# A change to a kernel

A Trainium2 kernel in raw Bass. Each change is traced through the code before it is run; then its result is given, and at the end why.

## The inputs

From the reference program:

~~~python
kernel_name = 'mk_adj_preln_d1_adj_256_b18c82'
_drawn_inputs = setup_inputs
def setup_inputs(seed: int = 0):
    np.random.seed(seed)
    _w = jnp.asarray
    def _rec_inputs():
        import jax
        import jax.numpy as jnp
        _gk = jax.random.key(seed)
        x = -0.000929 + 1 * jax.random.normal(jax.random.fold_in(_gk, 1), (8192, 256), jnp.float32)
        _w = (1.0 + jnp.arange(8192, dtype=jnp.float32)) ** -0.5
        _w = _w / _w.mean()
        _pij = jnp.clip(0.00195312 * _w[:, None] * _w[None, :], 0.0, 1.0)
        _a = jax.random.uniform(jax.random.fold_in(_gk, 2), (8192, 8192)) < _pij
        _a = jnp.logical_or(_a, jnp.eye(8192, dtype=bool))
        _af = _a.astype(jnp.float32)
        _af = _af * jax.random.uniform(jax.random.fold_in(_gk, 3), (8192, 8192), jnp.float32, 0.05, 1)
        adj = _af
        return x, adj
    x, adj = _rec_inputs()
    def _L0_gnn_setup():
        import jax, jax.numpy as jnp
        import numpy as np
        N = 4096
        IN = 256
        H = 8
        D = 32
        ALPHA = 0.2
        key = jax.random.key(seed)
        ks = jax.random.split(key, 9)
        xav = lambda k, sh: jax.random.normal(k, sh, jnp.float32) * np.float32(np.sqrt(2.0 / (sh[0] + sh[-1])))
        return {'x': jax.random.normal(ks[0], (N, IN), jnp.float32), 'adj_matrix': jax.random.uniform(ks[1], (N, N), jnp.float32), 'W': xav(ks[2], (H * D, IN)), 'We': xav(ks[3], (H, 1)), 'be': jnp.zeros((H,), jnp.float32), 'a_src': xav(ks[4], (H, D)), 'a_dst': xav(ks[5], (H, D)), 'Wr': xav(ks[6], (H * D, IN)), 'br': jnp.zeros((H * D,), jnp.float32)}
    _L0_gnn_all = _L0_gnn_setup()
    _L0_gnn_in = {k: v for k, v in _L0_gnn_all.items() if k in ('W', 'We', 'be', 'a_src', 'a_dst', 'Wr', 'br', )}
    del _L0_gnn_all
    return {
        "x": x,
        "adj": adj,
        "L0_gnn_W": _L0_gnn_in["W"],
        "L0_gnn_We": _L0_gnn_in["We"],
        "L0_gnn_be": _L0_gnn_in["be"],
        "L0_gnn_a_src": _L0_gnn_in["a_src"],
        "L0_gnn_a_dst": _L0_gnn_in["a_dst"],
        "L0_gnn_Wr": _L0_gnn_in["Wr"],
        "L0_gnn_br": _L0_gnn_in["br"],
    }
def setup_inputs(seed=0):
    import zlib
    import numpy as np
    out = dict(_drawn_inputs(seed))
    spreads = {'L0_gnn_be': (0.0, 2.0), 'L0_gnn_br': (0.0, 0.1)}
    factors = {'L0_gnn_We': 2.95, 'L0_gnn_a_src': 2.996}
    for name, (base, spread) in spreads.items():
        noise = np.random.default_rng([zlib.crc32(name.encode()), seed]).standard_normal(out[name].shape)
        drawn = base * np.exp(spread * noise) if base else spread * noise
        out[name] = jnp.asarray(drawn.astype(out[name].dtype))
    for name, factor in factors.items():
        out[name] = (out[name] * factor).astype(out[name].dtype)
    return out
~~~

## The kernel

This version passes the check below. Parts that the changes do not touch are left out, as marked.

~~~python
from contextlib import ExitStack
import numpy as np
import concourse.bass as bass
from concourse import mybir
ALU = mybir.AluOpType
ACT = mybir.ActivationFunctionType
F32 = mybir.dt.float32
U32 = mybir.dt.uint32
I32 = mybir.dt.int32
AX_X = mybir.AxisListType.X
P = 128
N = 8192
IN = 256
H = 8
D = 32
HD = H * D
TILES = N // P
UNITS = TILES // 2
ROW = HD + H
ALPHA = 0.2
EPS = 1e-5
NEG = -1e30
# ... lines 23 to 33 stand in the diff
        bounds.append(max(bounds[-1] + 8, int(round(N * (s / n) ** 2))))
    return bounds
def gat_kernel(nc, x, adj, W, We, be, a_src, a_dst, Wr, br, out):
    table = nc.dram_tensor("table", (N + PAD, ROW), F32, kind="Internal").ap()
# ... lines 38 to 43 stand in the diff
            return ctx.enter_context(nc.semaphore(name))
        banks = ctx.enter_context(nc.psum_tensor("banks", [P, 8, 512], F32))
        ps_hnT = banks[:, 0:2, :].rearrange("p u (b n) -> p u b n", b=2)
        ps_hd = banks[:, 2:6, 0:ROW + H].rearrange("p (u b) n -> p u b n", u=2)
        ps_dst = banks[:, 2:6, 384:512].rearrange("p (u b) n -> p u b n", u=2)
        ps_res = banks[:, 6:8, :].rearrange("p u (b n) -> p u b n", b=2)
# ... lines 50 to 56 stand in the diff
        w_all = sb("w_all", [P, 2, 528])
        eps = sb("eps", [P, 1])
# ... lines 59 to 86 stand in the diff
        rsum = sb("rsum", [P, H])
        rinv = sb("rinv", [P, H])
        res_sb = sb("res_sb", [P, 2, HD])
        out_sb = sb("out_sb", [P, 2, HD])
        gflat = gath[:, :, :].rearrange("p k r -> p (k r)")
        at = [0]
# ... lines 93 to 108 left out
        assert at[0] <= GSLOTS * ROW
        bias_m = gflat[:, 0:N]
        dst_bc = gflat[:, N:2 * N]
# ... lines 112 to 141 stand in the diff
        @block.sync
        def _(sp):
            sp.dma_start(w_sb, W.rearrange("(q p) n -> p q n", p=P)).then_inc(S["w_in"], 16)
            sp.dma_start(wr_sb, Wr.rearrange("(q p) n -> p q n", p=P)).then_inc(S["w_in"], 16)
            sp.dma_start(brow[:, :], br.rearrange("(a n) -> a n", a=1)).then_inc(S["small_in"], 16)
            sp.dma_start(be_all[:, :], be.partition_broadcast(P)).then_inc(S["small_in"], 16)
            sp.dma_start(we_all[:, :], We.rearrange("h a -> (h a)").partition_broadcast(P)).then_inc(S["small_in"], 16)
            sp.wait_ge(S["blk_zero"], 1)
            for q in range(2):
                for r in range(4):
                    h = 4 * q + r
                    for o, a in ((0, a_dst), (H, a_src)):
                        sp.dma_start(a_blk[D * r:D * r + D, q, o + h:o + h + 1],
                                     a[h, :].rearrange("(d a) -> d a", a=1)).then_inc(S["blk_in"], 16)
            with sp.Fori(0, UNITS // 4) as i:
                for q in range(4):
# ... lines 158 to 187 stand in the diff
                    sp.dma_start(dres[:, :], resid[bass.ts(t, P), :]).then_inc(S["d_res"], 16)
                    with sp.Fori(0, H // 2) as hp:
                        for b in range(2):
                            g = n * H + hp * 2 + b
# ... lines 192 to 202 stand in the diff
            pool.memset(eps[:, :], EPS).then_inc(S["eps_set"], 1)
            pool.memset(a_blk, 0.0).then_inc(S["blk_zero"], 1)
            pool.memset(flags[:, :], 1.0).then_inc(S["flag_init"], 1)
            for n, base in seg_base.items():
                bounds = segments(n)
                for s in range(n):
                    last = pool.memset(base[:, 8 * s:8 * s + 8], float(bounds[s] + PAD))
            last.then_inc(S["base_set"], 1)
            pool.wait_ge(S["ones_set"], 1)
            pool.affine_select(out=ident[:, :], in_=ones[:, :], compare_op=ALU.is_equal, fill=0.0,
                               base=0, pattern=[[-1, P]], channel_multiplier=1).then_inc(S["ident_set"], 1)
            with pool.Fori(0, UNITS // 2) as i:
                for q in range(2):
                    u = 2 * i + q
                    pool.wait_ge(S["hd_copied"], u + 1)
                    pool.dma_start(by_unit(table[PAD:, :], u), hd_sb[:, q, :, 0:ROW]).then_inc(S[f"hd_out{q}"], 16)
# ... lines 219 to 225 left out
                    pool.wait_ge(S[f"{q}{b}"], 16 * (UNITS // 2))
            pool.memset(gflat, 0.0).then_inc(S["gath_zero"], 1)
# ... lines 228 to 262 stand in the diff
            for c in range(2):
                dve.wait_ge(S["wt_done"], c + 1)
                v.tensor_copy(w_all[:, c, 0:HD], ps_w[:, 0:HD])
                v.tensor_copy(w_all[:, c, 272:528], ps_w[:, HD:2 * HD])
                v.tensor_copy(w_all[:, c, HD:HD + 16], ps_w2[:, 0:16]).then_inc(S["wt_copied"], 1)
            dve.sem_inc(S["x_free"], 4)
            dve.wait_ge(S["small_in"], 48)
            def normalize(u, q):
                i = u // 4 if isinstance(u, int) else u >> 2
                dve.wait_ge(S[f"x_in{q}"], 16 * i + 16)
                for b in range(2):
                    last = v.bn_stats(stat[:, q, b, :], x_sb[:, q, b, :])
                last.then_inc(S["bn_done"], 1)
                hold(dve, S["bn_done"], u + 1)
                for b in range(2):
                    last = v.bn_aggr(mv[:, q, b, :], stat[:, q, b, :])
# ... lines 279 to 284 left out
                for b in range(2):
                    last = v.tensor_scalar(hn[:, q % 2, b, :], x_sb[:, q, b, :], mv[:, q, b, 0:1],
                                           rstd[:, q, b:b + 1], ALU.subtract, ALU.mult)
                last.then_inc(S["hn_done"], 1)
            def add_biases(u, q):
# ... lines 290 to 299 left out
                dve.sem_inc(S["x_free"], 1)
# ... lines 301 to 308 left out
            for u in range(UNITS - 2, UNITS):
                add_biases(u, u % 4)
# ... lines 311 to 342 stand in the diff
                vb = val8[:, 0:VN].bitcast(U32)
                v.scalar_tensor_tensor(out=key_lo[:, 0:VN], in0=vb, scalar=LOW, in1=idx8[:, 0:VN],
# ... lines 345 to 410 stand in the diff
                                ).then_inc(S["z_ready"], 1)
                dve.wait_ge(S["exped"], c + 1)
                v.tensor_reduce(rsum[:, :], prob[:, 0:K * H].rearrange("p (k h) -> p h k", h=H), AX_X, ALU.add
                                ).then_inc(S["summed_p"], 1)
                dve.wait_ge(S["summed_p"], c + 1)
                v.reciprocal(rinv[:, :], rsum[:, :]).then_inc(S["recip"], 1)
                dve.wait_ge(S["recip"], c + 1)
                prv = prob[:, 0:K * H].rearrange("p (k h) -> p k h", h=H)
# ... lines 419 to 454 stand in the diff
                    hold(dve, S["d_mask"], n + 1)
                    def finish(g, h, b):
# ... lines 457 to 463 stand in the diff
                    def scores(g, h, b):
                        dve.wait_ge(S["d_dst"], g * 16 + 16)
                        dve.wait_ge(S["d_pv"], g + 1)
                        v.scalar_tensor_tensor(out=u_sb[b], in0=a_t, scalar=we_all[:, bass.ds(h, 1)], in1=dst_bc,
                                               op0=ALU.mult, op1=ALU.add).then_inc(S["d_u1"], 1)
                        hold(dve, S["d_u1"], g + 2)
                        v.tensor_tensor_reduce(u_sb[b], u_sb[b], bias_m, 1.0, -3e38, ALU.add, ALU.max,
                                               umax[:, b:b + 1]).then_inc(S["d_u2"], 1)
                        dve.wait_ge(S["d_u2"], g + 1)
                        v.tensor_tensor(ushift[:, b:b + 1], umax[:, b:b + 1],
                                        s_all[:, bass.ds(t, 1), bass.ds(h, 1)].rearrange("p a h -> p (a h)"),
                                        ALU.add).then_inc(S["d_m1"], 1)
                        dve.wait_ge(S["d_m1"], g + 1)
# ... lines 477 to 499 left out
                    leak(G + 7, 7, 1)
# ... lines 501 to 506 stand in the diff
            act.wait_ge(S["eps_set"], 1)
# ... lines 508 to 513 left out
            def copies(u, q):
                act.wait_ge(S["proj_done"], u + 1)
                if not isinstance(u, int) or u >= 2:
                    half = u // 2 if isinstance(u, int) else u >> 1
                    act.wait_ge(S[f"hd_out{q % 2}"], half * 16)
# ... lines 519 to 539 left out
            for b in range(2):
# ... lines 541 to 583 stand in the diff
                        s.activation(u_sb[b], u_sb[b], ACT.Identity,
                                     bias=s_all[:, bass.ds(t, 1), bass.ds(h, 1)].rearrange("p a h -> p (a h)")
                                     ).then_inc(S["d_src"], 1)
                    def head(g, h, b, last):
                        act.wait_ge(S["d_leak"], g + 1)
                        s.activation(u_sb[b], u_sb[b], ACT.Exp, bias=nmax[:, b:b + 1],
                                     accum_out=uden[:, b:b + 1]).then_inc(S["d_exp"], 1)
                        for q in range(16):
                            if q == 10 and not last:
                                add_source(g + 1, h + 1, 1 - b)
# ... lines 594 to 599 stand in the diff
                        for b in range(2):
                            head(G + hp * 2 + b, hp * 2 + b, b, False)
# ... lines 602 to 604 left out
                    act.dma_start(out[bass.ts(t, P), :], dout[:, :]).then_inc(S["d_out"], 16)
# ... lines 606 to 611 stand in the diff
            pe.wait_ge(S["ident_set"], 1)
            pe.wait_ge(S["w_in"], 32)
            pe.wait_ge(S["blk_in"], 16 * 16)
            for c in range(2):
# ... lines 616 to 620 left out
                for q in range(2):
                    last = m.matmul(ps_w2[:, 0:16], w_sb[:, q, c * P:(c + 1) * P], a_blk[:, q, :],
# ... lines 623 to 626 left out
            def turn(u, q):
                pe.wait_ge(S["hn_done"], u + 1)
                for b in range(2):
                    for c in range(2):
                        last = m.transpose(ps_hnT[:, q % 2, b, c * P:(c + 1) * P],
                                           hn[:, q % 2, b, c * P:(c + 1) * P], ident[:, :])
                last.then_inc(S["hnT_ps"], 1)
            def maps(u, q):
# ... lines 635 to 639 left out
                for b in range(2):
# ... lines 641 to 649 left out
                    last = m.matmul(ps_res[:, q, b, :], ones[0:1, :], brow[:, :], start=False, stop=True)
                last.then_inc(S["proj_done"], 1)
# ... lines 652 to 655 left out
            with pe.Fori(1, UNITS // 4) as i:
                for q in range(4):
# ... lines 658 to 676 stand in the diff
            m.matmul(ps_flag_row[0:1, 0:TILES], flagT[:, :], ident[0:TILES, 0:TILES], start=True, stop=True
                     ).then_inc(S["fl_row"], 1)
            pe.sem_inc(S["d_pv"], 2)
# ... lines 680 to 701 stand in the diff
                                for r in range(4):
                                    last = m.transpose(ps_pt[:, q % 2, r * P:(r + 1) * P],
                                                       u_sb[b][:, (4 * q + r) * P:(4 * q + r + 1) * P], ident[:, :])
                                last.then_inc(S["d_tr"], 1)
                                if q:
                                    weighted(q - 1)
# ... lines 708 to 714 stand in the diff
    import numpy as _np
# ... lines 716 to 720 left out
    for name in _INS:
        a = _np.ascontiguousarray(inputs[name])
        arrays[f"in_{name}_dram"] = a
        args.append(nc.dram_tensor(f"in_{name}_dram", a.shape, _mybir.dt.from_np(a.dtype), kind="ExternalInput").ap())
    for i, (shape, dtype) in enumerate(_OUTS):
        dt = _mybir.dt.from_np(_np.dtype(dtype))
        args.append(nc.dram_tensor(f"out_{i}_dram", shape, dt, kind="ExternalOutput").ap())
# ... lines 728 to 731 left out
~~~

## The check

Each version is built for the chip and then run in the instruction-level simulator with its race detector on. The run must end, and the outputs must be finite and agree with the reference within bounds. A version can fail by a data race, a semaphore race, a deadlock, NaN or inf, wrong values, a read of memory that it has not written, or a refusal by the build. The simulator fills memory that was never written with NaN and refuses most reads of bytes that still belong to an earlier tile. The race detector takes semaphore waits and drains, with what follows from them, as order. Queue order serves between TensorE's matmuls and transposes, except in the row-tile case below; on another engine it does not order a compute instruction's write after an earlier compute instruction's read, whatever the distance. It also counts as data races, when nothing orders them, two engines on one PSUM bank and 32-partition quadrant, reads included; two matmuls from different row tiles of one tiling mode into one bank and quadrant; and two Pool instructions in which different Q7 cores both read or both write the same 16 partitions, the cores being counted from each operand's start partition. A wait on an engine's compute instruction covers its earlier compute instructions. Most reads of SBUF or PSUM bytes last written under another tensor's name are refused, padding included.

## Change 1, to the kernel above

~~~diff
--- before.py
+++ after.py
@@ -23,11 +23,34 @@
 PAD = 64
 JBITS = 17
 LOW = (1 << JBITS) - 1
-GSLOTS = 96
-FIRST = 2
-PHASES = [(2, 4, 64, 48), (4, 8, 56, 48), (8, 16, 40, 24), (16, 32, 32, 16), (32, 64, 24, 16)]
-KMAX = max(p[2] for p in PHASES)
+GSLOTS = 94
+FIRST = 1
+PHASES = [(1, 2, 75, 96), (2, 3, 63, 48), (3, 4, 60, 48), (4, 5, 52, 48), (5, 6, 46, 48), (6, 7, 44, 48),
+          (7, 8, 42, 48), (8, 16, 38, 24), (16, 24, 31, 16), (24, 32, 28, 16), (32, 56, 23, 16), (56, 64, 21, 16)]
+KMAX = 8 * (max(p[2] for p in PHASES) // 8 + 1)
 VMAX = 8 * max(p[3] for p in PHASES)
+ACT_SLOTS = 8
+GROUP = 8
+class Phase:
+    def __init__(self, spec, landed):
+        self.t0, self.t1, self.K, self.segs = spec
+        self.n = self.t1 - self.t0
+        self.c0 = self.t0 - FIRST
+        self.rounds = self.K // 8 + 1
+        self.single = self.K > GSLOTS // 2
+        self.landed = landed
+        self.loop = self.n > 1
+    def slot0(self, b):
+        return 0 if self.single else b * (GSLOTS // 2)
+def plan():
+    landed, phases = [0, 0], []
+    for spec in PHASES:
+        ph = Phase(spec, list(landed))
+        assert ph.n == 1 or ph.n % 2 == 0
+        for c in range(ph.c0, ph.c0 + ph.n):
+            landed[c % 2] += 16 * ph.K
+        phases.append(ph)
+    return phases
 def segments(n):
     bounds = [0]
     for s in range(1, n + 1):
@@ -38,6 +61,7 @@
     resid = nc.dram_tensor("resid", (N, HD), F32, kind="Internal").ap()
     dst_rows = nc.dram_tensor("dst_rows", (H, N), F32, kind="Internal").ap()
     with ExitStack() as ctx:
+        phases = plan()
         def sb(name, shape, dt=F32):
             return ctx.enter_context(nc.sbuf_tensor(name, shape, dt))
         def sem(name):
@@ -50,7 +74,8 @@
         ps_w, ps_w2 = banks[:, 6, :], banks[:, 7, :]
         ps_sum = banks[:, 0:2, 0:HD]
         ps_pt = banks[:, 2:4, :]
-        ps_out = banks[:, 4:6, 0:D]
+        ps_acc = banks[0:D, 4:6, 0:P]
+        ps_out = banks[:, 4:6, 256:256 + D]
         ps_flag, ps_flag_row = banks[:, 6, :], banks[:, 7, :]
         ident = sb("ident", [P, P])
         ones = sb("ones", [P, P])
@@ -59,28 +84,24 @@
         brow = sb("brow", [1, HD])
         be_all = sb("be_all", [P, H])
         we_all = sb("we_all", [P, H])
-        seg_base = {n: sb(f"seg_base{n}", [P, n * 8]) for n in sorted({p[3] for p in PHASES})}
+        seg_base = {n: sb(f"seg_base{n}", [P, n * 8]) for n in sorted({ph.segs for ph in phases})}
         s_all = sb("s_all", [P, TILES, H])
         flags = sb("flags", [P, TILES])
         flagT = sb("flagT", [TILES, 1])
         flag_row = sb("flag_row", [1, TILES], I32)
+        group_row = sb("group_row", [1, TILES // GROUP], I32)
         adj_sb = sb("adj_sb", [P, 2, N])
         gath = sb("gath", [P, GSLOTS, ROW])
-        val8 = sb("val8", [P, VMAX])
-        idx8 = sb("idx8", [P, VMAX], U32)
-        jpad = sb("jpad", [P, VMAX], U32)
-        key_lo = sb("key_lo", [P, VMAX], U32)
-        key_hi = sb("key_hi", [P, VMAX], U32)
-        slot_lo = sb("slot_lo", [P, KMAX], U32)
-        slot_hi = sb("slot_hi", [P, KMAX], U32)
-        jcol = sb("jcol", [P, KMAX], U32)
-        far = sb("far", [P, KMAX])
+        work = sb("work", [P, 5 * VMAX + 4 * KMAX])
+        val8, idx8, jpad, key_lo, key_hi = (work[:, i * VMAX:(i + 1) * VMAX] for i in range(5))
+        idx8, jpad, key_lo, key_hi = (w.bitcast(U32) for w in (idx8, jpad, key_lo, key_hi))
+        slot_lo, slot_hi, jcol, far = (work[:, 5 * VMAX + i * KMAX:5 * VMAX + (i + 1) * KMAX] for i in range(4))
+        slot_lo, slot_hi, jcol = (w.bitcast(U32) for w in (slot_lo, slot_hi, jcol))
         offs = sb("offs", [P, 2, KMAX], U32)
-        aval = sb("aval", [P, KMAX], U32)
+        aval = sb("aval", [P, 2, KMAX], U32)
         ahi = sb("ahi", [P, KMAX], U32)
-        off_mask = sb("off_mask", [P, KMAX])
+        off_mask = sb("off_mask", [P, 2, KMAX])
         pre = sb("pre", [P, 2, KMAX * H])
-        z = sb("z", [P, KMAX * H])
         prob = sb("prob", [P, KMAX * H])
         flag8 = sb("flag8", [P, 1])
         rmax = sb("rmax", [P, H])
@@ -112,30 +133,43 @@
         u_sb = [adj_sb[:, 1, :], gflat[:, 2 * N:3 * N]]
         a_t = adj_sb[:, 0, :]
         pt_sb = pre[:, :, 0:512]
-        h_sb = sb("h_sb", [P, TILES * D])
+        ot_sb = sb("ot_sb", [D, 2, P])
+        h_sb = [work[:, 0:TILES * D], work[:, TILES * D:2 * TILES * D]]
         umax = sb("umax", [P, 2])
         ushift = sb("ushift", [P, 2])
         uleak = sb("uleak", [P, 2])
         nmax = sb("nmax", [P, 2])
         uden = sb("uden", [P, 2])
         urec = sb("urec", [P, 2])
-        dres = sb("dres", [P, HD])
-        dout = sb("dout", [P, HD])
+        dres = prob[:, 0:HD]
+        dout = prob[:, HD:2 * HD]
         S = {n: sem(n) for n in (
             "ones_set", "held", "ident_set", "blk_zero", "blk_in", "w_in", "small_in", "wt_done", "wt_copied",
             "x_in0", "x_in1", "x_in2", "x_in3", "x_free", "bn_done", "mv_done", "sd_done", "eps_set", "rstd_done", "hn_done", "hnT_ps", "hnT_done",
             "proj_done", "hd_copied", "dst_copied", "s_done", "res_done",
             "hd_out0", "hd_out1", "res_out0", "res_out1", "dst_out0", "dst_out1", "gath_zero", "pad_out", "base_set",
             "adj_in0", "adj_in1", "maxed", "scanned", "jadd", "jshift", "keyed", "masked_keys", "sorted_",
-            "dec1", "dec2", "dec3", "decoded", "az1", "az2", "pre_done", "offs_ready", "flag_a", "flag_b",
+            "dec1", "dec2", "decoded", "az1", "az2", "pre_done", "flag_a", "flag_b",
             "gath_in0", "gath_in1", "z1", "z2", "z3", "z_ready", "exped", "summed_p", "recip", "normed",
             "weighted", "tile_sum", "out_copied", "out_st0", "out_st1", "res_in0", "res_in1",
-            "fl_t", "fl_max", "fl_row", "fl_ready", "flag_init",
-            "d_adj", "d_free", "d_mask", "d_dst", "d_h", "d_u1", "d_u2", "d_m1", "d_m2", "d_m", "d_leak", "d_src", "d_exp",
+            "fl_t", "fl_max", "fl_row", "fl_ready", "gr_ready", "act_weighted", "flag_init",
+            "d_adj", "d_free", "d_mask", "d_dst", "d_h0", "d_h1", "d_acc", "d_ot", "d_oT", "d_u1", "d_u2", "d_m1", "d_m2", "d_m", "d_leak", "d_src", "d_exp",
             "d_tr", "d_ev", "d_used", "d_pv", "d_rec", "d_fin", "d_res", "d_out")}
         def hold(eng, semaphore, value):
             eng.wait_ge(semaphore, value)
             eng.sem_inc(S["held"], 1)
+        def flagged_tiles(eng, body):
+            with eng.Fori(0, TILES // GROUP) as gr:
+                some = eng.value_load(group_row[0:1, bass.ds(gr, 1)], min_val=0, max_val=1)
+                with eng.If(some > 0):
+                    with eng.Fori(0, GROUP) as r:
+                        t = gr * GROUP + r
+                        flag = eng.value_load(flag_row[0:1, bass.ds(t, 1)], min_val=0, max_val=1)
+                        with eng.If(flag > 0):
+                            body(eng, t)
+        def dve_parts(K):
+            n = K - ACT_SLOTS
+            return [(0, (n + 1) // 2), ((n + 1) // 2, n)]
         load_adj = lambda t: adj[bass.ts(t, P), :]
         by_unit = lambda a, u: a[bass.ts(u, 2 * P), :].rearrange("(b p) n -> p b n", p=P)
         block = ctx.enter_context(nc.Block())
@@ -158,30 +192,25 @@
                     u = 4 * i + q
                     sp.wait_ge(S["x_free"], u + 1)
                     sp.dma_start(x_sb[:, q, :, :], by_unit(x, u)).then_inc(S[f"x_in{q}"], 16)
-            c = 0
-            for t0, t1, K, NS in PHASES:
-                def load(t, c, b):
+            for ph in phases:
+                def load(j):
+                    t, c = j + ph.t0, j + ph.c0
+                    b = (ph.c0 + (j if isinstance(j, int) else parity)) % 2
+                    if not isinstance(c, int) or c >= 2:
+                        sp.wait_ge(S["scanned"], c - 1)
                     sp.dma_start(adj_sb[:, b, :], load_adj(t)).then_inc(S[f"adj_in{b}"], 16)
-                if t0 == FIRST:
-                    for t in range(t0, t1):
-                        if c >= 2:
-                            sp.wait_ge(S["scanned"], c - 1)
-                        load(t, c, t % 2)
-                        c += 1
+                if not ph.loop:
+                    load(0)
                 else:
-                    with sp.Fori(0, (t1 - t0) // 2) as i:
-                        for b in range(2):
-                            sp.wait_ge(S["scanned"], 2 * i + (c + b - 1))
-                            load(2 * i + (t0 + b), c, b)
-                    c += t1 - t0
+                    with sp.Fori(0, ph.n // 2) as i:
+                        for parity in range(2):
+                            load(2 * i + parity)
             sp.sem_inc(S["d_free"], 1)
             sp.sem_inc(S["d_u1"], 1)
             done = sp.alloc_register("dense_sp")
             sp.reg_mov(done, 0)
-            sp.wait_ge(S["fl_ready"], 1)
-            with sp.Fori(0, TILES) as t:
-                flag = sp.value_load(flag_row[0:1, bass.ds(t, 1)], min_val=0, max_val=1)
-                with sp.If(flag > 0):
+            sp.wait_ge(S["gr_ready"], 1)
+            def dense_tile(sp, t):
                     n = sp.snap(done)
                     sp.wait_ge(S["d_free"], n + 1)
                     sp.dma_start(a_t, load_adj(t)).then_inc(S["d_adj"], 16)
@@ -192,11 +221,12 @@
                             h = hp * 2 + b
                             sp.wait_ge(S["d_u1"], g + 1)
                             sp.dma_start(dst_bc, dst_rows[bass.ds(h, 1), :].partition_broadcast(P)[:, 0, :]).then_inc(S["d_dst"], 16)
-                            sp.wait_ge(S["d_pv"], g + 2)
-                            sp.dma_start(h_sb[:, :].rearrange("p (c d) -> p c d", d=D),
+                            sp.wait_ge(S["d_pv"], g + 1)
+                            sp.dma_start(h_sb[b][:, :].rearrange("p (c d) -> p c d", d=D),
                                          table[PAD:, :].rearrange("(c p) r -> p c r", p=P)[:, :, bass.ts(h, D)]
-                                         ).then_inc(S["d_h"], 16)
+                                         ).then_inc(S[f"d_h{b}"], 16)
                     sp.reg_add(done, done, 1)
+            flagged_tiles(sp, dense_tile)
         @block.gpsimd
         def _(pool):
             pool.memset(ones[:, :], 1.0).then_inc(S["ones_set"], 1)
@@ -228,35 +258,37 @@
             pool.wait_ge(S["gath_zero"], 1)
             pool.dma_start(table[0:PAD, :], gath[0:PAD, 0, :]).then_inc(S["pad_out"], 16)
             pool.wait_ge(S["pad_out"], 16)
-            c = 0
-            single = False
-            for t0, t1, K, NS in PHASES:
-                if single and K <= GSLOTS // 2:
-                    pool.wait_ge(S["tile_sum"], c)
-                single = K > GSLOTS // 2
-                def gather(i):
-                    for b in range(2):
-                        if not isinstance(i, int) or c + b:
-                            pool.wait_ge(S["tile_sum"], 2 * i + (c + b - (0 if single else 1)))
-                        hold(pool, S["offs_ready"], 2 * i + (c + b + 1))
-                        g0 = 0 if single else b * (GSLOTS // 2)
-                        for k in range(K):
-                            pool.indirect_dma_start(
-                                gath[:, g0 + k, :], None, table[:, :],
-                                bass.IndirectOffsetOnAxis(ap=offs[:, b, k:k + 1], axis=0),
-                                bounds_check=N + PAD - 1, oob_is_err=False).then_inc(S[f"gath_in{b}"], 16)
-                if t1 - t0 == 2:
-                    gather(0)
+            def gather(ph, j, b, after_single):
+                c, t, K = j + ph.c0, j + ph.t0, ph.K
+                pool.wait_ge(S["decoded"], c + 1)
+                pv = pre[:, b, 0:K * H].rearrange("p (k h) -> p k h", h=H)
+                g = nc.gpsimd
+                g.tensor_tensor(pv, aval[:, b, 0:K].bitcast(F32).unsqueeze(2).to_broadcast([P, K, H]),
+                                we_all[:, :].unsqueeze(1).to_broadcast([P, K, H]), ALU.mult).then_inc(S["az1"], 1)
+                pool.wait_ge(S["az1"], c + 1)
+                g.tensor_tensor(pv, pv, s_all[:, bass.ds(t, 1), :].to_broadcast([P, K, H]), ALU.add
+                                ).then_inc(S["az2"], 1)
+                pool.wait_ge(S["az2"], c + 1)
+                g.tensor_tensor(pv, pv, off_mask[:, b, 0:K].unsqueeze(2).to_broadcast([P, K, H]), ALU.add
+                                ).then_inc(S["pre_done"], 1)
+                behind = 0 if ph.single or after_single else 1
+                if not isinstance(c, int) or c - behind > 0:
+                    hold(pool, S["tile_sum"], c - behind)
+                for k in range(K):
+                    pool.indirect_dma_start(
+                        gath[:, ph.slot0(b) + k, :], None, table[:, :],
+                        bass.IndirectOffsetOnAxis(ap=offs[:, b, k:k + 1], axis=0),
+                        bounds_check=N + PAD - 1, oob_is_err=False).then_inc(S[f"gath_in{b}"], 16)
+            was_single = [False, False]
+            for ph in phases:
+                if not ph.loop:
+                    gather(ph, 0, ph.c0 % 2, was_single[1])
                 else:
-                    with pool.Fori(0, (t1 - t0) // 2) as i:
-                        gather(i)
-                c += t1 - t0
-        def gather_counts():
-            base, at = [], 0
-            for t0, t1, K, NS in PHASES:
-                base.append(at)
-                at += (t1 - t0) // 2 * 16 * K
-            return base
+                    assert not any(was_single) and not ph.single
+                    with pool.Fori(0, ph.n // 2) as i:
+                        for q in range(2):
+                            gather(ph, 2 * i + q, (ph.c0 + q) % 2, False)
+                was_single = [was_single[1], ph.single]
         @block.vector
         def _(dve):
             v = nc.vector
@@ -311,32 +343,35 @@
             dve.wait_ge(S["base_set"], 1)
             dve.wait_ge(S["flag_init"], 1)
             dve.wait_ge(S["s_done"], UNITS)
-            bases = gather_counts()
-            rounds_before = []
-            r = 0
-            for t0, t1, K, NS in PHASES:
-                rounds_before.append(r)
-                r += (t1 - t0) * (2 * (K // 8))
-            def scan(ph, j, b):
-                t0, t1, K, NS = PHASES[ph]
-                c = j + (t0 - FIRST)
-                VN = 8 * NS
-                bounds = segments(NS)
-                hold(dve, S[f"adj_in{b}"], (c // 2 if isinstance(c, int) else c >> 1) * 16 + 16)
+            sorted_before, r = [], 0
+            for ph in phases:
+                sorted_before.append(r)
+                r += ph.n * 2 * ph.rounds
+            def halved(c):
+                return c // 2 if isinstance(c, int) else c >> 1
+            def scan(p, j, b):
+                ph = phases[p]
+                c, t, K, R = j + ph.c0, j + ph.t0, ph.K, ph.rounds
+                VN = 8 * ph.segs
+                bounds = segments(ph.segs)
+                hold(dve, S[f"adj_in{b}"], halved(c) * 16 + 16)
                 a = adj_sb[:, b, :]
-                for s in range(NS):
+                for s in range(ph.segs):
                     last = v.max(val8[:, 8 * s:8 * s + 8], a[:, bounds[s]:bounds[s + 1]])
                 last.then_inc(S["maxed"], 1)
                 hold(dve, S["maxed"], c + 1)
-                for s in range(NS):
+                for s in range(ph.segs):
                     last = v.max_index(idx8[:, 8 * s:8 * s + 8], val8[:, 8 * s:8 * s + 8],
                                        a[:, bounds[s]:bounds[s + 1]])
                 last.then_inc(S["scanned"], 1)
                 v.tensor_reduce(flag8[:, :], val8[:, 0:VN].rearrange("p (s e) -> p s e", e=8)[:, :, 7],
                                 AX_X, ALU.max).then_inc(S["flag_a"], 1)
                 dve.wait_ge(S["scanned"], c + 1)
-                v.tensor_tensor(jpad[:, 0:VN], idx8[:, 0:VN], seg_base[NS][:, :], ALU.add).then_inc(S["jadd"], 1)
+                v.tensor_tensor(jpad[:, 0:VN], idx8[:, 0:VN], seg_base[ph.segs][:, :], ALU.add).then_inc(S["jadd"], 1)
                 dve.wait_ge(S["jadd"], c + 1)
+                v.scalar_tensor_tensor(out=jpad[:, 0:VN], in0=val8[:, 0:VN], scalar=0.0, in1=jpad[:, 0:VN],
+                                       op0=ALU.is_gt, op1=ALU.mult).then_inc(S["masked_keys"], 1)
+                dve.wait_ge(S["masked_keys"], c + 1)
                 v.tensor_scalar(idx8[:, 0:VN], jpad[:, 0:VN], JBITS, None, ALU.logical_shift_left
                                 ).then_inc(S["jshift"], 1)
                 dve.wait_ge(S["jshift"], c + 1)
@@ -345,66 +380,51 @@
                                        op0=ALU.bitwise_and, op1=ALU.bitwise_or)
                 v.scalar_tensor_tensor(out=key_hi[:, 0:VN], in0=vb, scalar=JBITS, in1=idx8[:, 0:VN],
                                        op0=ALU.logical_shift_right, op1=ALU.bitwise_or).then_inc(S["keyed"], 1)
-                dve.wait_ge(S["keyed"], c + 1)
+                hold(dve, S["keyed"], c + 1)
                 kl, kh = key_lo[:, 0:VN].bitcast(F32), key_hi[:, 0:VN].bitcast(F32)
-                for k in (kl, kh):
-                    last = v.scalar_tensor_tensor(out=k, in0=val8[:, 0:VN], scalar=0.0, in1=k,
-                                                  op0=ALU.is_gt, op1=ALU.mult)
-                last.then_inc(S["masked_keys"], 1)
-                hold(dve, S["masked_keys"], c + 1)
-                sl, sh = slot_lo[:, 0:K].bitcast(F32), slot_hi[:, 0:K].bitcast(F32)
-                R = K // 8
+                sl, sh = slot_lo[:, 0:8 * R].bitcast(F32), slot_hi[:, 0:8 * R].bitcast(F32)
                 for q in range(R):
                     s8 = slice(8 * q, 8 * q + 8)
                     v.max(sl[:, s8], kl)
                     v.max(sh[:, s8], kh).then_inc(S["sorted_"], 1)
-                    hold(dve, S["sorted_"], j * (2 * R) + (rounds_before[ph] + 2 * q + 1))
+                    hold(dve, S["sorted_"], j * (2 * R) + (sorted_before[p] + 2 * q + 1))
                     if q < R - 1:
                         v.match_replace(kl, sl[:, s8], kl, 0.0)
                         v.match_replace(kh, sh[:, s8], kh, 0.0).then_inc(S["sorted_"], 1)
                     else:
                         v.tensor_scalar(jcol[:, 0:K], slot_lo[:, 0:K], JBITS, None, ALU.logical_shift_right
                                         ).then_inc(S["sorted_"], 1)
-                    hold(dve, S["sorted_"], j * (2 * R) + (rounds_before[ph] + 2 * q + 2))
+                    hold(dve, S["sorted_"], j * (2 * R) + (sorted_before[p] + 2 * q + 2))
                 v.tensor_scalar(far[:, 0:K], jcol[:, 0:K], 1.0, float(2 * N), ALU.is_lt, ALU.mult)
-                v.tensor_scalar(off_mask[:, 0:K], jcol[:, 0:K], 1.0, NEG, ALU.is_lt, ALU.mult).then_inc(S["dec1"], 1)
-                dve.wait_ge(S["dec1"], c + 1)
-                if ph > 0 or not isinstance(j, int) or j >= 2:
-                    pass
-                v.tensor_tensor(offs[:, b, 0:K], jcol[:, 0:K], far[:, 0:K], ALU.add).then_inc(S["offs_ready"], 1)
+                v.tensor_scalar(off_mask[:, b, 0:K], jcol[:, 0:K], 1.0, NEG, ALU.is_lt, ALU.mult
+                                ).then_inc(S["dec1"], 1)
                 v.tensor_scalar(ahi[:, 0:K], slot_hi[:, 0:K], JBITS, 0x7FFFFFFF, ALU.logical_shift_left,
                                 ALU.bitwise_and).then_inc(S["dec2"], 1)
+                dve.wait_ge(S["dec1"], c + 1)
+                v.tensor_tensor(offs[:, b, 0:K], jcol[:, 0:K], far[:, 0:K], ALU.add)
                 dve.wait_ge(S["dec2"], c + 1)
-                v.scalar_tensor_tensor(out=aval[:, 0:K], in0=slot_lo[:, 0:K], scalar=LOW, in1=ahi[:, 0:K],
-                                       op0=ALU.bitwise_and, op1=ALU.bitwise_or).then_inc(S["dec3"], 1)
+                v.scalar_tensor_tensor(out=aval[:, b, 0:K], in0=slot_lo[:, 0:K], scalar=LOW, in1=ahi[:, 0:K],
+                                       op0=ALU.bitwise_and, op1=ALU.bitwise_or).then_inc(S["decoded"], 1)
                 dve.wait_ge(S["flag_a"], c + 1)
-                t = j + t0
-                v.tensor_tensor(flags[:, bass.ds(t, 1)], flag8[:, :], sl[:, K - 1:K], ALU.max
+                v.tensor_tensor(flags[:, bass.ds(t, 1)], flag8[:, :], sl[:, K:K + 1], ALU.max
                                 ).then_inc(S["flag_b"], 1)
-                dve.wait_ge(S["dec3"], c + 1)
-                pv = pre[:, b, 0:K * H].rearrange("p (k h) -> p k h", h=H)
-                v.tensor_tensor(pv, aval[:, 0:K].bitcast(F32).unsqueeze(2).to_broadcast([P, K, H]),
-                                we_all[:, :].unsqueeze(1).to_broadcast([P, K, H]), ALU.mult).then_inc(S["az1"], 1)
-                dve.wait_ge(S["az1"], c + 1)
-                v.tensor_tensor(pv, pv, s_all[:, bass.ds(t, 1), :].to_broadcast([P, K, H]), ALU.add).then_inc(S["az2"], 1)
-                dve.wait_ge(S["az2"], c + 1)
-                v.tensor_tensor(pv, pv, off_mask[:, 0:K].unsqueeze(2).to_broadcast([P, K, H]), ALU.add
-                                ).then_inc(S["pre_done"], 1)
-            def edges(ph, j, b):
-                t0, t1, K, NS = PHASES[ph]
-                c = j + (t0 - FIRST)
-                g0 = 0 if K > GSLOTS // 2 else b * (GSLOTS // 2)
-                half = j // 2 if isinstance(j, int) else j >> 1
-                dve.wait_ge(S[f"gath_in{b}"], half * (16 * K) + (bases[ph] + 16 * K))
+            def edges(p, j, b):
+                ph = phases[p]
+                c, K, g0 = j + ph.c0, ph.K, ph.slot0(b)
+                if isinstance(j, int):
+                    turn = (j - (b - ph.c0) % 2) // 2
+                else:
+                    turn = j >> 1
+                dve.wait_ge(S[f"gath_in{b}"], turn * (16 * K) + (ph.landed[b] + 16 * K))
                 dve.wait_ge(S["pre_done"], c + 1)
-                zv = z[:, 0:K * H].rearrange("p (k h) -> p k h", h=H)
-                v.tensor_tensor(zv, pre[:, b, 0:K * H].rearrange("p (k h) -> p k h", h=H),
-                                gath[:, g0:g0 + K, HD:ROW], ALU.add).then_inc(S["z1"], 1)
+                z = pre[:, b, 0:K * H]
+                zv = z.rearrange("p (k h) -> p k h", h=H)
+                v.tensor_tensor(zv, zv, gath[:, g0:g0 + K, HD:ROW], ALU.add).then_inc(S["z1"], 1)
                 dve.wait_ge(S["z1"], c + 1)
-                v.scalar_tensor_tensor(out=z[:, 0:K * H], in0=z[:, 0:K * H], scalar=ALPHA, in1=z[:, 0:K * H],
+                v.scalar_tensor_tensor(out=z, in0=z, scalar=ALPHA, in1=z,
                                        op0=ALU.mult, op1=ALU.max).then_inc(S["z2"], 1)
                 dve.wait_ge(S["z2"], c + 1)
-                zh = z[:, 0:K * H].rearrange("p (k h) -> p h k", h=H)
+                zh = z.rearrange("p (k h) -> p h k", h=H)
                 v.tensor_reduce(rmax[:, :], zh, AX_X, ALU.max).then_inc(S["z3"], 1)
                 dve.wait_ge(S["z3"], c + 1)
                 v.tensor_tensor(zv, zv, rmax[:, :].unsqueeze(1).to_broadcast([P, K, H]), ALU.subtract
@@ -419,36 +439,35 @@
                 v.tensor_tensor(prv, prv, rinv[:, :].unsqueeze(1).to_broadcast([P, K, H]), ALU.mult
                                 ).then_inc(S["normed"], 1)
                 dve.wait_ge(S["normed"], c + 1)
-                for q in range(2):
-                    ks = K // 2
-                    gv = gath[:, g0 + q * ks:g0 + (q + 1) * ks, 0:HD].rearrange("p k (h d) -> p k h d", d=D)
-                    pb = prob[:, q * ks * H:(q + 1) * ks * H].rearrange("p (k h) -> p k h", h=H)
-                    v.tensor_tensor(gv, gv, pb.unsqueeze(3).to_broadcast([P, ks, H, D]), ALU.mult
+                for lo, hi in dve_parts(K):
+                    gv = gath[:, g0 + lo:g0 + hi, 0:HD].rearrange("p k (h d) -> p k h d", d=D)
+                    pb = prob[:, lo * H:hi * H].rearrange("p (k h) -> p k h", h=H)
+                    v.tensor_tensor(gv, gv, pb.unsqueeze(3).to_broadcast([P, hi - lo, H, D]), ALU.mult
                                     ).then_inc(S["weighted"], 1)
+            par = lambda ph, q: (ph.c0 + q) % 2
             scan(0, 0, 0)
-            for ph, (t0, t1, K, NS) in enumerate(PHASES):
-                n = t1 - t0
-                if n > 2:
-                    with dve.Fori(0, n // 2 - 1) as i:
-                        scan(ph, 2 * i + 1, 1)
-                        edges(ph, 2 * i, 0)
-                        scan(ph, 2 * i + 2, 0)
-                        edges(ph, 2 * i + 1, 1)
-                scan(ph, n - 1, 1)
-                edges(ph, n - 2, 0)
-                if ph + 1 < len(PHASES):
-                    scan(ph + 1, 0, 0)
-                edges(ph, n - 1, 1)
+            for p, ph in enumerate(phases):
+                if ph.loop:
+                    with dve.Fori(0, ph.n // 2 - 1) as i:
+                        for q in range(2):
+                            scan(p, 2 * i + (q + 1), par(ph, q + 1))
+                            edges(p, 2 * i + q, par(ph, q))
+                    scan(p, ph.n - 1, par(ph, 1))
+                    edges(p, ph.n - 2, par(ph, 0))
+                if p + 1 < len(phases):
+                    scan(p + 1, 0, par(phases[p + 1], 0))
+                edges(p, ph.n - 1, par(ph, ph.n - 1))
             dve.wait_ge(S["fl_t"], 1)
             v.tensor_reduce(flagT[:, :], ps_flag[0:TILES, 0:P], AX_X, ALU.max).then_inc(S["fl_max"], 1)
             dve.wait_ge(S["fl_row"], 1)
             v.tensor_scalar(flag_row[:, :], ps_flag_row[0:1, 0:TILES], 0.0, None, ALU.is_gt).then_inc(S["fl_ready"], 1)
+            dve.wait_ge(S["fl_ready"], 1)
+            v.tensor_reduce(group_row[:, :], flag_row[:, :].rearrange("p (g r) -> p g r", r=GROUP), AX_X, ALU.max
+                            ).then_inc(S["gr_ready"], 1)
             done = dve.alloc_register("dense_dve")
             dve.reg_mov(done, 0)
-            dve.wait_ge(S["fl_ready"], 1)
-            with dve.Fori(0, TILES) as t:
-                flag = dve.value_load(flag_row[0:1, bass.ds(t, 1)], min_val=0, max_val=1)
-                with dve.If(flag > 0):
+            dve.wait_ge(S["gr_ready"], 1)
+            def dense_tile(dve, t):
                     n = dve.snap(done)
                     dve.wait_ge(S["d_adj"], n * 16 + 16)
                     v.tensor_scalar(bias_m, a_t, 0.0, NEG, ALU.is_le, ALU.mult).then_inc(S["d_mask"], 1)
@@ -457,7 +476,7 @@
                         dve.wait_ge(S["d_exp"], g + 1)
                         v.reciprocal(urec[:, b:b + 1], uden[:, b:b + 1]).then_inc(S["d_rec"], 1)
                         dve.wait_ge(S["d_rec"], g + 1)
-                        dve.wait_ge(S["d_pv"], g + 3)
+                        dve.wait_ge(S["d_oT"], g + 1)
                         v.scalar_tensor_tensor(out=dout[:, bass.ts(h, D)], in0=ps_out[:, b, :],
                                                scalar=urec[:, b:b + 1], in1=dres[:, bass.ts(h, D)],
                                                op0=ALU.mult, op1=ALU.add).then_inc(S["d_fin"], 1)
@@ -501,6 +520,7 @@
                     finish(G + 6, 6, 0)
                     finish(G + 7, 7, 1)
                     dve.reg_add(done, done, 1)
+            flagged_tiles(dve, dense_tile)
         @block.scalar
         def _(act):
             s = nc.scalar
@@ -541,43 +561,51 @@
                 act.wait_ge(S[f"res_out{b}"], 16 * (UNITS // 2))
             def load_res(t, b):
                 act.dma_start(res_sb[:, b, :], resid[bass.ts(t, P), :]).then_inc(S[f"res_in{b}"], 16)
-            def tile(ph, j, b, i):
-                t0, t1, K, NS = PHASES[ph]
-                c = j + (t0 - FIRST)
-                t = j + t0
-                c2 = i + (t0 - FIRST) // 2
+            def exps(p, j, b):
+                ph = phases[p]
+                c, K = j + ph.c0, ph.K
                 act.wait_ge(S["z_ready"], c + 1)
-                s.activation(prob[:, 0:K * H], z[:, 0:K * H], ACT.Exp).then_inc(S["exped"], 1)
+                s.activation(prob[:, 0:K * H], pre[:, b, 0:K * H], ACT.Exp).then_inc(S["exped"], 1)
+                act.wait_ge(S["normed"], c + 1)
+                for k in range(K - ACT_SLOTS, K):
+                    for h in range(H):
+                        g = gath[:, ph.slot0(b) + k, h * D:(h + 1) * D]
+                        last = s.activation(g, g, ACT.Copy, scale=prob[:, k * H + h:k * H + h + 1])
+                last.then_inc(S["act_weighted"], 1)
+            def store(p, j, b):
+                ph = phases[p]
+                c, t = j + ph.c0, j + ph.t0
                 act.wait_ge(S["tile_sum"], c + 1)
-                if not isinstance(c2, int) or c2:
-                    act.wait_ge(S[f"out_st{b}"], c2 * 16)
+                if not isinstance(c, int):
+                    act.wait_ge(S[f"out_st{b}"], (c >> 1) * 16)
+                elif c >= 2:
+                    act.wait_ge(S[f"out_st{b}"], c // 2 * 16)
                 s.activation(out_sb[:, b, :], ps_sum[:, b, :], ACT.Copy).then_inc(S["out_copied"], 1)
-                load_res(t + 2, b) if not (isinstance(t, int) and t + 2 >= TILES) else None
+                if not isinstance(t, int) or t + 2 < TILES:
+                    load_res(t + 2, b)
                 act.wait_ge(S["out_copied"], c + 1)
                 act.dma_start(out[bass.ts(t, P), :], out_sb[:, b, :]).then_inc(S[f"out_st{b}"], 16)
             load_res(FIRST, 0)
             load_res(FIRST + 1, 1)
-            for ph, (t0, t1, K, NS) in enumerate(PHASES):
-                pairs = (t1 - t0) // 2
-                body = pairs - 1 if t1 == TILES else pairs
-                if body == 1:
-                    tile(ph, 0, 0, 0)
-                    tile(ph, 1, 1, 0)
-                else:
-                    with act.Fori(0, body) as i:
-                        for b in range(2):
-                            tile(ph, 2 * i + b, b, i)
-                if t1 == TILES:
-                    for b in range(2):
-                        tile(ph, 2 * (pairs - 1) + b, b, pairs - 1)
+            par = lambda ph, q: (ph.c0 + q) % 2
+            exps(0, 0, 0)
+            for p, ph in enumerate(phases):
+                if ph.loop:
+                    with act.Fori(0, ph.n // 2 - 1) as i:
+                        for q in range(2):
+                            exps(p, 2 * i + (q + 1), par(ph, q + 1))
+                            store(p, 2 * i + q, par(ph, q))
+                    exps(p, ph.n - 1, par(ph, 1))
+                    store(p, ph.n - 2, par(ph, 0))
+                if p + 1 < len(phases):
+                    exps(p + 1, 0, par(phases[p + 1], 0))
+                store(p, ph.n - 1, par(ph, ph.n - 1))
             for b in range(2):
-                act.wait_ge(S[f"out_st{b}"], 16 * ((TILES - FIRST) // 2))
+                act.wait_ge(S[f"out_st{b}"], 16 * ((TILES - FIRST + 1 - b) // 2))
             done = act.alloc_register("dense_act")
             act.reg_mov(done, 0)
-            act.wait_ge(S["fl_ready"], 1)
-            with act.Fori(0, TILES) as t:
-                flag = act.value_load(flag_row[0:1, bass.ds(t, 1)], min_val=0, max_val=1)
-                with act.If(flag > 0):
+            act.wait_ge(S["gr_ready"], 1)
+            def dense_tile(act, t):
                     n = act.snap(done)
                     def add_source(g, h, b):
                         act.wait_ge(S["d_m"], g + 1)
@@ -594,6 +622,8 @@
                             act.wait_ge(S["d_tr"], g * 16 + (q + 1))
                             act.wait_ge(S["d_used"], g * 16 + (q + 1))
                             s.activation(pt_sb[:, q % 2, :], ps_pt[:, q % 2, :], ACT.Copy).then_inc(S["d_ev"], 1)
+                        act.wait_ge(S["d_acc"], g + 1)
+                        s.activation(ot_sb[:, b, :], ps_acc[:, b, :], ACT.Copy).then_inc(S["d_ot"], 1)
                     G = n * H
                     add_source(G, 0, 0)
                     with act.Fori(0, H // 2 - 1) as hp:
@@ -606,6 +636,7 @@
                     act.wait_ge(S["d_out"], n * 16 + 16)
                     act.sem_inc(S["d_free"], 1)
                     act.reg_add(done, done, 1)
+            flagged_tiles(act, dense_tile)
         @block.tensor
         def _(pe):
             m = nc.tensor
@@ -658,19 +689,28 @@
                     turn(4 * i + q, q)
                     maps(4 * i + (q - 1), (q - 1) % 4)
             maps(UNITS - 1, 3)
-            for ph, (t0, t1, K, NS) in enumerate(PHASES):
-                with pe.Fori(0, (t1 - t0) // 2) as i:
-                    for b in range(2):
-                        c = 2 * i + (b + t0 - FIRST)
-                        g0 = 0 if K > GSLOTS // 2 else b * (GSLOTS // 2)
-                        pe.wait_ge(S[f"res_in{b}"], i * 16 + 16 * ((t0 - FIRST) // 2 + 1))
-                        m.matmul(ps_sum[:, b, :], ident[:, :], res_sb[:, b, :], start=True, stop=False)
-                        for k in range(K):
-                            if k % (K // 2) == 0:
-                                pe.wait_ge(S["weighted"], c * 2 + (k // (K // 2) + 1))
-                            last = m.matmul(ps_sum[:, b, :], ident[:, :], gath[:, g0 + k, 0:HD],
-                                            start=False, stop=(k == K - 1))
-                        last.then_inc(S["tile_sum"], 1)
+            def tile_sums(ph, j, b):
+                c, K, g0 = j + ph.c0, ph.K, ph.slot0(b)
+                pe.wait_ge(S[f"res_in{b}"], (c // 2 if isinstance(c, int) else c >> 1) * 16 + 16)
+                if not isinstance(c, int) or c >= 2:
+                    pe.wait_ge(S["out_copied"], c - 1)
+                m.matmul(ps_sum[:, b, :], ident[:, :], res_sb[:, b, :], start=True, stop=False)
+                for n, (lo, hi) in enumerate(dve_parts(K)):
+                    pe.wait_ge(S["weighted"], c * 2 + (n + 1))
+                    for k in range(lo, hi):
+                        m.matmul(ps_sum[:, b, :], ident[:, :], gath[:, g0 + k, 0:HD], start=False, stop=False)
+                pe.wait_ge(S["act_weighted"], c + 1)
+                for k in range(K - ACT_SLOTS, K):
+                    last = m.matmul(ps_sum[:, b, :], ident[:, :], gath[:, g0 + k, 0:HD],
+                                    start=False, stop=(k == K - 1))
+                last.then_inc(S["tile_sum"], 1)
+            for ph in phases:
+                if not ph.loop:
+                    tile_sums(ph, 0, ph.c0 % 2)
+                else:
+                    with pe.Fori(0, ph.n // 2) as i:
+                        for q in range(2):
+                            tile_sums(ph, 2 * i + q, (ph.c0 + q) % 2)
             pe.wait_ge(S["flag_b"], TILES - FIRST)
             m.transpose(ps_flag[0:TILES, 0:P], flags[:, :], ident[:, :]).then_inc(S["fl_t"], 1)
             pe.wait_ge(S["fl_max"], 1)
@@ -680,22 +720,20 @@
             pe.sem_inc(S["d_used"], 2)
             done = pe.alloc_register("dense_pe")
             pe.reg_mov(done, 0)
-            pe.wait_ge(S["fl_ready"], 1)
-            with pe.Fori(0, TILES) as t:
-                flag = pe.value_load(flag_row[0:1, bass.ds(t, 1)], min_val=0, max_val=1)
-                with pe.If(flag > 0):
+            pe.wait_ge(S["gr_ready"], 1)
+            def dense_tile(pe, t):
                     n = pe.snap(done)
                     with pe.Fori(0, H // 2) as hp:
                         for b in range(2):
                             g = n * H + hp * 2 + b
                             pe.wait_ge(S["d_exp"], g + 1)
-                            pe.wait_ge(S["d_h"], g * 16 + 16)
-                            hv = h_sb[:, :].rearrange("p (c d) -> p c d", d=D)
+                            pe.wait_ge(S[f"d_h{b}"], n * (16 * H // 2) + (hp * 16 + 16))
+                            hv = h_sb[b][:, :].rearrange("p (c d) -> p c d", d=D)
                             def weighted(q):
                                 pe.wait_ge(S["d_ev"], g * 16 + (q + 1))
                                 for r in range(4):
-                                    last = m.matmul(ps_out[:, b, :], pt_sb[:, q % 2, r * P:(r + 1) * P],
-                                                    hv[:, 4 * q + r, :], start=(q == 0 and r == 0),
+                                    last = m.matmul(ps_acc[:, b, :], hv[:, 4 * q + r, :],
+                                                    pt_sb[:, q % 2, r * P:(r + 1) * P], start=(q == 0 and r == 0),
                                                     stop=(q == 15 and r == 3))
                                 return last.then_inc(S["d_used"], 1)
                             for q in range(16):
@@ -708,7 +746,11 @@
                             weighted(15)
                             pe.wait_ge(S["d_used"], (g + 1) * 16 + 2)
                             pe.sem_inc(S["d_pv"], 1)
+                            pe.sem_inc(S["d_acc"], 1)
+                            hold(pe, S["d_ot"], g + 1)
+                            m.transpose(ps_out[:, b, :], ot_sb[:, b, :], ident[0:D, 0:D]).then_inc(S["d_oT"], 1)
                     pe.reg_add(done, done, 1)
+            flagged_tiles(pe, dense_tile)
 _INS = ["x", "adj", "L0_gnn_W", "L0_gnn_We", "L0_gnn_be", "L0_gnn_a_src", "L0_gnn_a_dst", "L0_gnn_Wr", "L0_gnn_br"]
 _OUTS = [((N, HD), "float32")]
 def kernel(**inputs):
~~~

### Trace

1. Hunks in order.
- Constants: GSLOTS 94, FIRST 1, twelve phases, KMAX = 8*(75//8+1) = 80, VMAX = 768, `Phase`, `plan()`.
- PSUM: new `ps_acc` (banks 4:6, partitions 0:32, columns 0:128); `ps_out` moves to columns 256:288.
- SBUF: scan buffers become views of `work`; `aval` and `off_mask` doubled; `z` dropped; `group_row`, `ot_sb`; `h_sb` two views of `work`; `dres`, `dout` views of `prob`.
- Semaphores: `d_h0/1`, `d_acc`, `d_ot`, `d_oT`, `gr_ready`, `act_weighted` added; `dec3`, `offs_ready`, `d_h` removed.
- `flagged_tiles`, `dve_parts`.
- SP: adjacency loads per phase; h load waits `d_pv` g+1.
- Pool: takes over the three `pre` operations, then gathers.
- DVE: `scan` reworked, `edges` in place in `pre`, group reduce, `finish` waits `d_oT`.
- ACT: `tile` split into `exps` and `store`; copy of `ps_acc`.
- PE: `tile_sums`; swapped dense matmul; output transpose.

2. Shapes. `work` has 5*768+4*80 = 4160 floats; `h_sb` needs 2*2048 = 4096 and fits. `prob` has 640, `dout` ends at 512. `pt_sb` needs 512 of 640. The dense views need 3N = 24576 floats of `gflat`; 94*264 = 24816 fits. K=75 gives 10 rounds, 80 slots, and `sl[:, 75:76]` is written. Half of GSLOTS is 47, so K=75, 63, 60, 52 (c=0..3) are single; K=46 in slot0 47 ends at 93.

3. SBUF bytes per partition: `adj_sb` 65536, `gath` 99264, `work` 16640, `pre` 5120, `prob` 2560, offs/aval/off_mask 1920, `ahi` 320, seg_base 3072+1536+768+512 = 5888, `s_all` 2048, `w_all` 4224, res/out 4096, ident/ones 1024, `brow` 1024, `ot_sb` 1024, `flags` and `flag_row` 512. Sum: 211200, plus about 300 of small tensors, about 211500. The Trainium skill, "SBUF — State Buffer", gives about 208 KiB usable. About 1.4 KiB is left, so it fits narrowly; alignment padding is not stated.

4. Single-slot gathers. For c=1..3, `behind` = 0 and Pool holds on `tile_sum` ≥ c. c=4 has `was_single[1]` true and waits 4. c=5 has `behind` 1, waits `tile_sum` ≥ 4, writes slots 47..90; tile 3 used 0..51 and is summed at count 4; tile 4 uses 0..45. Disjoint. c=6 writes 0..41 after `tile_sum` ≥ 5, tile 4 done. The assert at c0=7 sees phases c=5, 6, neither single.

5. Does the DVE order deadlock with the single tiles? DVE runs scan(0), scan(1), edges(0), scan(2), edges(1). Pool gather(1) needs `decoded` 2 and `tile_sum` 1. `tile_sum` 1 needs `weighted` 2 from edges(0), `act_weighted` 1 from exps(0), and `res_in0`. All are available. ACT runs exps(0), exps(1), store(0). exps(1) needs edges(1), which needs gather(1), hence `tile_sum` 1, free of store(0). `tile_sums(2)` waits `out_copied` 1 and `res_in0` 32 from store(0), which follows exps(1). No cycle arises.

6. Counts. `gath_in`: phase (8,16) has c0=7, landed[1] = 16*(63+52+44); j=0, b=1, turn 0 waits landed+16*38. j=7, b=0: turn = (7−1)//2 = 3, four tiles of parity 0. j=6: turn 3, b=1. Both right. Final `out_st`: 63 tiles, b=0 gives 32, b=1 gives 31, matching c=0..62. The last loop trip of the last phase has j=5, t+2 = 63, in range; t=62, 63 skip `load_res`.

7. Is Pool's write of `pre[:, b]` for tile c ordered after ACT's Exp read for c−2? Pool waits `decoded` c+1 from scan(c), which follows edges(c−2) on DVE, where `exped` c−1 was waited. Closed. scan(c) rewrites `aval`, `off_mask`, `offs` half b; edges(c−2) waited `pre_done` and `gath_in`. Pool's reads of `we_all` and `s_all` follow DVE's waits on `small_in` and `s_done` through `decoded`.

8. `prob` now has an ACT reader. edges(c+1) writes it after `exped`, raised by the Exp of c+1, a later ACT instruction. The Exp of c+1 itself, however, writes `prob[:, 0:K*H]` on ACT after ACT's own `scale=prob[...]` reads of tile c. ACT waits only on `z_ready` c+2, and in store(c−1) on `tile_sum` c, `out_copied` c. Does any of these follow `act_weighted` c+1? `out_copied` c is raised by the store(c−1) copy, an ACT instruction issued after exps(c), and a wait covers the earlier ones: from c=1 on it is closed. For c=0 no store lies between exps(0) and exps(1). `z_ready` 2 needs `gath_in1`, issued after `tile_sum` 1, which follows PE's wait on `act_weighted` 1. Closed as well. DVE's reads of `prob` in the weighting of c precede the instruction that raises `z_ready` c+2.

9. Same-engine order in `scan`. The in-place mask of `jpad` waits `jadd`; the shift into `idx8` follows `masked_keys`. The flag write reads `sl` last in scan(c); scan(c+1) rewrites it after waiting `maxed`, a later DVE instruction, which covers it. `val8` likewise. Empty slots get jpad 0 and val 0, so the key is 0 as before. `rmax` is read before `z_ready` and covered by later waits.

10. `ps_sum` and `res_sb`. `tile_sums(c)` waits `out_copied` c−1, the ACT read of bank b for c−2. `load_res` follows `tile_sum` c+1. Ordered.

11. Dense PSUM, banks 4+b. PE writes `ps_acc` (quadrant 0); `d_acc` follows the wait on `d_used`; ACT copies; PE holds on `d_ot`, transposes; DVE reads after `d_oT`. Is the accumulation of g+2 in the same bank ordered after finish(g)? It waits `d_exp` g+3, needing `d_leak` g+3 from DVE. The tail prints `leak(G+7)` before `finish(G+6)`, so leak(g+1) precedes finish(g), and leak(g+2) would follow it; the loop body is left out. The transpose uses 32 rows, another tiling than the full-row accumulation, and is separated from it by `d_ot`. The next head's matmuls use banks 2:4 and the other bank. `ot_sb[b]` rewritten at g+2 follows `d_acc` g+3: that chain runs through `d_used` on later PE matmuls, covering the transpose.

12. `h_sb[b]` load for g waits `d_pv` g+1, preset 2, so head g−2 is done: same buffer, closed. The first load into `work` and `dres` into `prob` follow `gr_ready`, a late DVE instruction, and PE's last waits in `tile_sums` precede the flag transpose. `d_h{b}` counts: 64n+16hp+16, four loads per tile per buffer. `dres` reload waits are left out; `d_free` precedes it. Tile 0 keeps flag 1.0 and goes dense.

13. New operands. Pool's `tensor_tensor` operands all lie in SBUF from partition 0, so each Q7 core stays on its partitions, with waits between them. `tensor_reduce` max on I32 0/1 values and the mask writing U32 below 2^24 are exact in fp32. The Trainium skill does not say whether a register-indexed broadcast operand on Pool or a Copy with pointer scale is refused.

14. Weighing. No printed line shows a certain fault. The riskiest new accesses are the Exp overwrite of `prob` for c=1, closed by Pool's hold on `tile_sum`, and the shared banks 4:6, closed by `d_ot`, `d_oT` and the leak order. Residual risks: the narrow SBUF margin, operand legality on Pool, and dense-loop lines left out. A pass is forecast.

Verdict before the run: it passes the check (chance of passing: 62 in 100).

### Result

The version passed the check.

## Why change 1 passed

A near version failed with a data race:

~~~text
PsumBankConflict: PSUM bank conflict (core 0): PE WRITE(banks) and the earlier Activation READ(banks) both use PSUM bank 0, partitions 0-31, and nothing orders them: the earlier instruction is Activation instruction #261 and engine PE is only synchronized with Activation instructions through #260.
Prior Instruction I-7776 : ACT Activation wait:S[tile_sum]>=1 out=[dt.float32@out_sb_set:[[512, 128], [1, 256]]] in=[dt.float32@banks_set:[[4096, 128], [1, 256]], 0, 1, 0] func=ActivationFunctionType.Copy  update:S[out_copied]++1
[cut]
~~~

From that version to this one:

~~~diff
--- before.py
+++ after.py
@@ -693,4 +693,6 @@
                 c, K, g0 = j + ph.c0, ph.K, ph.slot0(b)
                 pe.wait_ge(S[f"res_in{b}"], (c // 2 if isinstance(c, int) else c >> 1) * 16 + 16)
+                if not isinstance(c, int) or c >= 2:
+                    pe.wait_ge(S["out_copied"], c - 1)
                 m.matmul(ps_sum[:, b, :], ident[:, :], res_sb[:, b, :], start=True, stop=False)
                 for n, (lo, hi) in enumerate(dve_parts(K)):
@@ -746,5 +748,5 @@
                             pe.sem_inc(S["d_pv"], 1)
                             pe.sem_inc(S["d_acc"], 1)
-                            pe.wait_ge(S["d_ot"], g + 1)
+                            hold(pe, S["d_ot"], g + 1)
                             m.transpose(ps_out[:, b, :], ot_sb[:, b, :], ident[0:D, 0:D]).then_inc(S["d_oT"], 1)
                     pe.reg_add(done, done, 1)
~~~

The place most at risk is `ps_sum[:, b, :]`, PSUM bank b, which PE rewrites every second tile while ACT copies it out in `store`. The rule comes from the check and from the Trainium skill, "PSUM — Partial Sum Buffer": two engines on one bank and quadrant need a semaphore order. On trn2 a collision gives an error status and wrong reads.

The change reorders ACT to exps(0), exps(1), store(0), exps(2). Without `pe.wait_ge(S["out_copied"], c - 1)`, the opening `start=True` matmul of tile c waits only on `res_in{b}`. The DMA behind it, `load_res(t + 2, b)`, is issued after the copy is queued, not after it completes. For c = 2, PE's last wait on an ACT instruction is `act_weighted` 2, from exps(1), just before store(0)'s copy.

The message fits: I-7776 is the Copy from bank 0 into `out_sb` under `tile_sum`>=1, Activation #261, and PE is synchronized only through #260. The message does not print the PE write, but `tile_sums(1)` writes bank 1 only, so PE's first write to bank 0 after `act_weighted` 2 is that matmul. The added wait asks for `out_copied` 1 at c = 2, which I-7776 raises. The other differing line, the `hold` on `d_ot`, stands before a transpose into banks 4:6 and does not touch bank 0.

The old kernel had no such wait and passed. There each Exp followed the previous tile's copy on ACT, and PE likely inherited the order through `exped` and `weighted`.

The trace in hindsight. The forecast was right. Step 10 decided it: `out_copied` c−1 orders the `ps_sum` rewrite after ACT's read, the pair the near version broke. Step 14 ranked other accesses as riskier.

Step 8 holds. ACT runs exps(c), store(c−1), exps(c+1) from c=1. The `out_copied` c wait does cover exps(c), so that holds; only "in store(c−1) on `tile_sum` c, `out_copied` c" omits the `out_st` wait, which changes nothing. Two details are false, without effect on the verdict. Step 9's "`val8` likewise" names the wrong wait: scan(c+1) rewrites `val8` before its `maxed` wait, and the order comes from scan(c)'s own waits on `flag_a`, `masked_keys` and `keyed`. Step 2's "K=46 in slot0 47" never occurs: K=46 is c=4 alone, with b=0 and slots 0..45, as step 4 says.

Step 3 sums to 211200, plus the small tensors. Steps 11 and 12 rested on left-out dense-loop lines. The pass settles the SBUF fit and Pool operand legality for the build and simulator, not the chip.

To carry over. When a change reorders an evacuating engine's queue, check that the `start=True` matmul reusing a PSUM bank waits, directly or through a chain of waits, on the copy's own semaphore or on a later compute instruction or drain of that engine. A DMA issued from that queue after the copy does not show the copy has finished, unless the engine waited for or drained the copy before issuing it.
